# A change to a kernel

A Trainium2 kernel in raw Bass. Each change is traced through the code before it is run; then its result is given, and at the end why.

## The inputs

From the reference program:

~~~python
kernel_name = 'mk_xattn_ffn_d1_seqx_r4_190d19'
~~~

The reference program's inputs, by name, type and shape:

~~~text
x: float32 [16, 256, 256]
ctx_1024: float32 [16, 256, 256]
L0_xattn_Wq: float32 [256, 16, 64]
L0_xattn_bq: float32 [16, 64]
L0_xattn_Wk: float32 [256, 16, 64]
L0_xattn_bk: float32 [16, 64]
L0_xattn_Wv: float32 [256, 16, 64]
L0_xattn_bv: float32 [16, 64]
L0_xattn_Wo: float32 [16, 64, 256]
L0_xattn_bo: float32 [256]
L0_ffn_wq: float32 [256, 256]
L0_ffn_bq: float32 [256]
L0_ffn_wk: float32 [256, 256]
L0_ffn_bk: float32 [256]
L0_ffn_wv: float32 [256, 256]
L0_ffn_bv: float32 [256]
L0_ffn_wo: float32 [256, 256]
L0_ffn_bo: float32 [256]
L0_ffn_ln1_g: float32 [256]
L0_ffn_ln1_b: float32 [256]
L0_ffn_ln2_g: float32 [256]
L0_ffn_ln2_b: float32 [256]
L0_ffn_wr: float32 [256, 8]
L0_ffn_w1: float32 [8, 256, 1024]
L0_ffn_b1: float32 [8, 1024]
L0_ffn_w2: float32 [8, 1024, 256]
L0_ffn_b2: float32 [8, 256]
~~~

## The kernel

This version passes the check below. Parts that the changes do not touch are left out, as marked.

~~~python
from contextlib import ExitStack
import concourse.bass as bass
from concourse import mybir
F32 = mybir.dt.float32
F32R = mybir.dt.float32r
BF16 = mybir.dt.bfloat16
I32 = mybir.dt.int32
U32 = mybir.dt.uint32
ALU = mybir.AluOpType
ACT = mybir.ActivationFunctionType
AX_X = mybir.AxisListType.X
P = 128
# ... lines 13 to 15 left out
def xattn_moe(nc, x, ctx, Wq, bq, Wk, bk, Wv, bv, Wo, bo, swq, sbq, swk, sbk, swv, sbv, swo, sbo,
              g1, b1n, g2, b2n, wr, w1, b1, w2, b2, out):
    B, S, D = x.shape
    _, H, HD = Wq.shape
    E, _, F = w1.shape
    T = B * S
    C = -(-T // 4)
    KD, TT = D // P, S // P
    HT = H * HD // P
    SD = D // H
    GX, GY = H // 2, H // 4
    FT = F // P
# ... lines 28 to 36 stand in the diff
    whole = ExitStack()
    with whole:
        def sem(name):
            return whole.enter_context(nc.semaphore(name))
        def psum(name):
            return whole.enter_context(nc.psum_tensor(name, [P, 512], F32))
        def keep(name, shape, dt=F32):
            return whole.enter_context(nc.sbuf_tensor(name, shape, dt))
# ... lines 45 to 47 left out
        Dn = [psum(f"dense{k}") for k in range(2)]
        ident = keep("ident", [P, P])
# ... lines 50 to 52 left out
        desc = keep("desc", [P, E])
        g2c, b2c = keep("g2c", [P, KD]), keep("b2c", [P, KD])
        part_a = ExitStack()
        def sa(name, shape, dt=F32):
            return part_a.enter_context(nc.sbuf_tensor(name, shape, dt))
        def pair(name, shape):
            return sa(name + "_hi", shape, F32R), sa(name + "_lo", shape, F32R)
        Wqs, Wks, Wvs = (pair(n, [P, KD, H * HD]) for n in ("Wq", "Wk", "Wv"))
        Wos = pair("Wo", [P, HT, D])
        swqs, swks, swvs, swos = (pair(n, [P, KD, D]) for n in ("swq", "swk", "swv", "swo"))
# ... lines 63 to 76 left out
        OY = sa("self_out_T", [P, 2, S])
        O2 = sa("O2", [P, TT, D])
        tf = sa("affine_T", [P, KD, S])
        xt, ct, tn, xb, z, zk, xk, n2 = (sa(n, [P, TT, D]) for n in
                                         ("xt", "ct", "tn", "xb", "z", "zk", "xk", "n2"))
        bo_r, sbo_r = sa("bo_r", [P, D]), sa("sbo_r", [P, D])
# ... lines 83 to 85 left out
        wrs = sa("wrs", [P, KD, E])
        NX = P // 2 + HT
        nm = sa("neg_max", [P, TT, NX])
        nmy = sa("self_neg_max", [P, TT, H])
# ... lines 90 to 95 stand in the diff
        rcx, rcy = sa("rcx", [P, TT * 2]), sa("rcy", [P, TT * 4])
        st = sa("ln_st", [P, TT, 6])
        zs, xs = ((st, sa(f"mv_{n}", [P, TT, 2]), rs) for n, rs in (("z_n1", rs_zn), ("x_n2", rs_xn)))
        stats = {"z": zs, "n1": zs, "x": xs, "n2": xs}
        R = sa("route", [P, TT, 16])
        mr = sa("masked_ranks", [P, TT, 2, E])
        eq, m1 = mr[:, 0, :, :], mr[:, 1, :, :]
        L2 = sa("L2", [P, TT, E])
        M = sa("masks", [P, TT, 2, E], BF16)
        slot, oob = L2[:, :, 0:2], L2[:, :, 2:4]
        slot_u = sa("slot_u", [P, TT, 2], U32)
        tok_i = sa("tok_i", [P, TT], I32)
        part_a.close()
        part_c = ExitStack()
        def sc(name, shape, dt=F32):
            return part_c.enter_context(nc.sbuf_tensor(name, shape, dt))
        w1s, w2s = sc("w1s", [P, KD, F]), sc("w2s", [P, FT, D])
        W1 = [(sc(f"W1h{k}", [P, KD, F], F32R), sc(f"W1l{k}", [P, KD, F], F32R)) for k in range(2)]
        W2 = [(sc(f"W2h{k}", [P, FT, D], F32R), sc(f"W2l{k}", [P, FT, D], F32R)) for k in range(2)]
        b1e = [sc(f"b1e{k}", [P, FT]) for k in range(2)]
        b2e = [sc(f"b2e{k}", [P, D]) for k in range(2)]
        Xg = [sc(f"Xg{k}", [P, 2, D]) for k in range(2)]
        XTf = sc("XTf", [P, KD, 256])
        XT = [(sc(f"XTh{k}", [P, KD, 256], F32R), sc(f"XTl{k}", [P, KD, 256], F32R)) for k in range(2)]
# ... lines 120 to 126 stand in the diff
        tabs, tabf = sc("tabs", [NI, 2, P], I32), sc("tabf", [NI, 2, P])
# ... lines 128 to 147 stand in the diff
        rs_link = {n: sem(f"rs_link_{n}") for n in ("x", "z", "n1", "n2")}
        bn_link = {n: sem(f"bn_link_{n}") for n in ("x", "z", "n1", "n2")}
        ln_done = {n: sem(f"ln_{n}") for n in ("x", "z", "n1", "n2")}
        dense_full, dense_hi, dense_free = ([sem(f"dense{k}_{n}") for k in range(2)] for n in ("full", "hi", "free"))
        scoresT_full, scoresT_exp = ([sem(f"scoresT{k}_{n}") for k in range(2)] for n in ("full", "exp"))
        scores_full, scores_free = ([sem(f"scores{k}_{n}") for k in range(2)] for n in ("full", "free"))
# ... lines 154 to 159 left out
        st_base, st_n2, st_r = sem("st_base"), sem("st_n2"), sem("st_r")
# ... lines 161 to 173 left out
        wo_stage = O[:, :, :].rearrange("p a b -> p (a b)").rearrange("p (t n) -> p t n", n=D)
        def by_row(w):
            return w.rearrange("(k p) n -> p k n", p=P)
        weight_parts = [
# ... lines 178 to 185 left out
            ((xk[:, :, :], by_row(swv)), split(xk[:, :, :], [m[:, :, :] for m in swvs])),
# ... lines 187 to 190 left out
        def first(b, n=1):
            return isinstance(b, int) and b < n
        def hold(eng, s, value):
            eng.wait_ge(s, value)
            if not isinstance(value, int):
                eng.nop(nofuse=True)
# ... lines 197 to 205 left out
        LOOP, LOOP_END = 4, B - 3
# ... lines 207 to 291 left out
        def pe_qk(pe, i, kind, n):
# ... lines 293 to 296 left out
            if n == 0:
                pe.wait_ge(*is_free("T0" if kind == "q" else "T1", i))
                if first(b):
                    pe.wait_ge(w_lo, 1 if kind == "q" else 2)
# ... lines 301 to 327 left out
        def pe_Y1(pe, i, t):
# ... lines 329 to 336 left out
            for q in range(TT):
                for s in range(2):
                    rows = slice(64 * s, 64 * s + 3 * SD)
# ... lines 340 to 381 left out
        def pe_Y2(pe, i, u):
# ... lines 383 to 390 left out
            for j in range(2):
                for s in range(2):
                    rows = slice(64 * s, 64 * s + 3 * SD + 1)
# ... lines 394 to 491 left out
        def pe_P3aT(pe, i):
# ... lines 493 to 497 left out
            pe_transpose_in(pe, O2, dense("P3aT")).then_inc(dense_full[dbank["P3aT"]], 1)
# ... lines 499 to 514 left out
        def pe_logits(pe, i):
# ... lines 516 to 519 left out
            for t in range(TT):
                for k in range(KD):
                    last = pe.matmul(dense("logits")[:, t * E:(t + 1) * E], tf[:, k, t * P:(t + 1) * P], wrs[:, k, :],
# ... lines 523 to 539 left out
        def pe_biases(pe):
# ... lines 541 to 543 left out
            for t in range(HT):
                pe.matmul(Op[1][:, 0:D], bvc[:, t:t + 1].to_broadcast([P, P]), wo_stage[:, t, :],
                          start=t == 0, stop=t == HT - 1)
            for t in range(KD):
                last = pe.matmul(Op[1][:, D:2 * D], sbvc[:, t:t + 1].to_broadcast([P, P]), n2[:, t, :],
                                 start=t == 0, stop=t == KD - 1)
            last.then_inc(bias_full, 1)
        cnt_full, idsT_full = sem("cnt_full"), sem("idsT_full")
        xt_hi, pool_link, vx_ones, pool_b2, ld_tab2 = (sem(n) for n in (
            "xt_hi", "pool_link", "vx_ones", "pool_b2", "ld_tab2"))
        ld_b1, ld_b2 = [sem(f"ld_b1_{k}") for k in range(2)], [sem(f"ld_b2_{k}") for k in range(2)]
        cx_full, m1_full, m2_full = sem("cx_full"), sem("m1_full"), sem("m2_full")
        xt_ready, relu_done, h_hi, h_ready, y_ready = (sem(n) for n in (
# ... lines 557 to 573 stand in the diff
            body(0)
            with eng.Fori(1, NG // 8 - 1) as j:
                body(j)
            body(NG // 8 - 1)
        def c_T(pe, j, k):
# ... lines 579 to 582 left out
            if not (first(j) and k == 0):
                pe.wait_ge(xtf_ready, g)
            for q in range(2):
                for d in range(KD):
                    last = pe.transpose(bank(TB)[:, d, q * P:(q + 1) * P], Xg[r][:, q, d * P:(d + 1) * P], ident[:, :])
            last.then_inc(cx_full, 1)
        def c_M1(pe, j, k):
# ... lines 590 to 593 left out
            for c in range(4):
                if not (first(j) and k == 0):
# ... lines 596 to 602 left out
        def c_M2(pe, j, k):
            g, e2, r = j * 8 + k, (k // 4) % 2, k % 2
            pe.wait_ge(h_ready, g * 4 + 4)
            if not (first(j) and k < 2):
                pe.wait_ge(y_ready, g - 1)
# ... lines 608 to 613 left out
        def _(pe):
# ... lines 615 to 732 left out
            iterations(pe, body)
            for k in range(2):
                pe.wait_ge(dense_free[k], D_USE[k].total())
# ... lines 736 to 742 stand in the diff
                    if k < 7 or not (isinstance(j, int) and j == NG // 8 - 1):
                        c_T(pe, j, k + 1) if k < 7 else c_T(pe, j + 1, 0)
                    c_M1(pe, j, k)
                    if k or not first(j):
                        c_M2(pe, j, k - 1)
            groups(pe, body_c)
            c_M2(pe, NG // 8 - 1, 7)
        @blk.scalar
        def _(act):
            def split_hi(tensors):
                for n in tensors:
                    act.wait_ge(ld_w[n], 16)
                    for src, h, _ in weight_parts[n][1]:
                        last = act.activation(h, src, ACT.Copy)
                    last.then_inc(w_hi, 1)
            def T(i, n):
                b, job = i + 1, f"T{n}"
# ... lines 760 to 763 left out
            def qk(i, kind, n):
                b, job = i + 1, f"{kind}{n}"
# ... lines 766 to 768 left out
                dst, bias = (QT, bqc) if kind == "q" else (KT, bkc)
# ... lines 770 to 791 left out
            def x_exp(i, p):
                if not has(i):
                    return
                for s in range(2):
                    act.wait_ge(scoresT_full[s], ST_USE.upto(f"X{p}", i))
                    wait_some(act, x2_av, i * H + 2 * p - 1 + s if not first(i) or p else 0)
# ... lines 798 to 806 left out
            def y_out_T(i, g):
# ... lines 808 to 814 left out
                act.activation(OY[:, g % 2, :], Op[1][:, 0:S], ACT.Copy).then_inc(oy_out, 1)
# ... lines 816 to 969 left out
            act.wait_ge(ids_ready, 1)
# ... lines 971 to 975 left out
            act.activation(bb[2][:, :], bb[2][:, :], ACT.Exp).then_inc(exb, 1)
# ... lines 977 to 985 left out
        def _(dve):
# ... lines 987 to 989 left out
            dve.tensor_tensor(pick_x[:, :], ident[:, 0:HT], ident[:, 64:64 + HT], ALU.add).then_inc(consts, 1)
# ... lines 991 to 996 left out
            def ln_stats(n, src, b):
                st, mv, _ = stats[n]
# ... lines 999 to 1005 left out
            def ln_apply(n, src, dst, b):
                _, mv, rs = stats[n]
# ... lines 1008 to 1080 left out
            def xnorm(i, g):
# ... lines 1082 to 1089 left out
                dve.tensor_tensor(O[:, :, g * 2 * HD:(g + 1) * 2 * HD].rearrange("p q (a c) -> p q a c", a=2),
                                  o[:, :, :, 0:HD], r.unsqueeze(3).to_broadcast([P, TT, 2, HD]),
                                  ALU.mult).then_inc(xo_norm, 1)
            def ynorm(i, g):
# ... lines 1094 to 1104 left out
                dve.tensor_tensor(O2[:, :, g * 4 * SD:(g + 1) * 4 * SD].rearrange("p q (a c) -> p q a c", a=4),
                                  o[:, :, :, 0:SD], r.unsqueeze(3).to_broadcast([P, TT, 4, SD]),
                                  ALU.mult).then_inc(dense_free[dbank[job]], 1)
# ... lines 1108 to 1153 left out
            def over(ap, n=TT):
                return ap.unsqueeze(2).to_broadcast([P, n, E])
            def router(b, part):
# ... lines 1157 to 1159 left out
                L = R[:, :, 0:E]
                if part == 0:
                    dve.wait_ge(*is_full("logits", b + 3))
                    if not first(b):
                        dve.wait_ge(st_r, b * 16)
                    dve.tensor_copy(R[:, :, 0:E], dense("logits")[:, 0:TT * E].rearrange("p (t e) -> p t e", e=E))\
# ... lines 1166 to 1169 left out
                    link(dve.tensor_tensor(m1[:, :, :], eq[:, :, :], each(desc[:, :]), ALU.mult))
                elif part == 1:
                    link(dve.tensor_reduce(R[:, :, 10], m1[:, :, :], AX_X, ALU.max))
                    link(dve.tensor_tensor(m1[:, :, :], each(desc[:, :]), over(R[:, :, 10]), ALU.is_equal))
                    link(dve.scalar_tensor_tensor(L2[:, :, :], m1[:, :, :], -3.0e38, L, ALU.mult, ALU.add))
                elif part == 2:
                    link(dve.tensor_reduce(R[:, :, 13], L2[:, :, :], AX_X, ALU.max))
                    link(dve.tensor_tensor(eq[:, :, :], L2[:, :, :], over(R[:, :, 13]), ALU.is_equal))
                    link(dve.tensor_tensor(L2[:, :, :], eq[:, :, :], each(desc[:, :]), ALU.mult))
# ... lines 1179 to 1183 left out
            def ranks(b, part):
# ... lines 1185 to 1187 left out
                if part == 0:
                    dve.wait_ge(*is_full("ranks", b + 3))
                    dve.wait_ge(masks_ready, b + 1)
                    dve.tensor_tensor(mr[:, :, :, :], dense("ranks")[:, 0:32].rearrange("p (t a e) -> p t a e", t=TT, a=2),
                                      M[:, :, :, :], ALU.mult).then_inc(dense_free[dbank["ranks"]], 1)
                    link(dve.tensor_tensor(macc[:, :], macc[:, :], M[:, 0, :, :].rearrange("p a e -> p (a e)"),
                                           ALU.add))
                    dve.tensor_tensor(macc[:, :], macc[:, :], M[:, 1, :, :].rearrange("p a e -> p (a e)"), ALU.add)\
                       .then_inc(macc_ready, 1)
                    dve.wait_ge(*is_free("ranks", b + 3))
                    link(dve.tensor_reduce(R[:, :, 8:10], mr[:, :, :, :], AX_X, ALU.add))
                elif part == 1:
                    link(dve.tensor_scalar(slot[:, :, :], R[:, :, 10:12], -float(C), float(E * C), ALU.mult, ALU.add))
                    link(dve.tensor_tensor(slot[:, :, 0], slot[:, :, 0], R[:, :, 8], ALU.add))
                    link(dve.scalar_tensor_tensor(slot[:, :, 1], slot[:, :, 1], float(C - 1), R[:, :, 9],
                                                  ALU.add, ALU.subtract))
                else:
                    link(dve.tensor_scalar(oob[:, :, :], R[:, :, 8:10], float(C), FAR, ALU.is_ge, ALU.mult))
                    link(dve.tensor_tensor(slot[:, :, :], slot[:, :, :], oob[:, :, :], ALU.add))
                    if not first(b):
                        dve.wait_ge(scattered, b * 64)
                    link(dve.tensor_copy(tok_i[:, :], tok_f[:, :]))
                    link(dve.tensor_scalar(tok_f[:, :], tok_f[:, :], float(S), None, ALU.add))
# ... lines 1211 to 1213 left out
            lnx_apply(0)
            split_lo([0])
            T_lo(-1, 0)
            T_lo(-1, 1)
            split_lo([1])
            dve.wait_ge(ld_small, 16 * SMALL)
            for s in zeroed:
                dve.wait_ge(s, 16)
            lnx_stats(1)
            qk_lo(-1, "q", 0)
            qk_lo(-1, "k", 0)
            lnx_apply(1)
# ... lines 1226 to 1240 left out
            def body(i):
                lnz_stats(i - 1)
                T_lo(i, 0)
                if first(i):
                    split_lo([3])
                    dve.wait_ge(bias_full, 1)
                    dve.tensor_tensor(bo_r[:, :], Op[1][:, 0:D], bo_r[:, :], ALU.add)
                    dve.tensor_tensor(sbo_r[:, :], Op[1][:, D:2 * D], sbo_r[:, :], ALU.add).then_inc(bias_ready, 1)
# ... lines 1249 to 1268 left out
                if first(i):
# ... lines 1270 to 1317 left out
            link(dve.tensor_copy(cnt[:, :], Dn[1][:, 0:16]))
            link(dve.tensor_copy(tabf[:, :, :], tabs[:, :, :]))
            link(dve.tensor_scalar(spos_i[:, :], spos_i[:, :], C - 1, None, ALU.bitwise_and))
            link(dve.tensor_copy(spos[:, :], spos_i[:, :]))
            link(dve.tensor_tensor(own_e[:, :], own_e[:, :], cnt[0:NI, 0:E], ALU.mult))
            link(dve.tensor_reduce(cnt_own[:, :], own_e[:, :], AX_X, ALU.add))
# ... lines 1324 to 1332 stand in the diff
                r1, r2, f1, f2, v1, v2 = (Rv[:, :, c] for c in range(8, 14))
                dve.tensor_tensor(ex[:, :, :], Rv[:, :, 0:E], over(v1, NT), ALU.subtract).then_inc(exb_in, 1)
                dve.tensor_tensor(bb[2][:, :], v2, v1, ALU.subtract).then_inc(exb_in, 1)
                dve.wait_ge(exb, 2)
                link(dve.tensor_reduce(bb[0][:, :], ex[:, :, :], AX_X, ALU.add))
                link(dve.reciprocal(bb[1][:, :], bb[0][:, :]))
                link(dve.tensor_tensor(bb[2][:, :], bb[2][:, :], bb[1][:, :], ALU.mult))
                link(dve.tensor_tensor(ex[:, :, :], each(desc[:, :], NT), over(f2, NT), ALU.is_equal))
                link(dve.tensor_tensor(ex[:, :, :], ex[:, :, :], each(cnt[:, 0:E], NT), ALU.mult))
                link(dve.tensor_reduce(bb[3][:, :], ex[:, :, :], AX_X, ALU.add))
                link(dve.tensor_tensor(bb[3][:, :], bb[3][:, :], r2, ALU.add))
                link(dve.scalar_tensor_tensor(bb[4][:, :], r1, float(C), bb[1][:, :], ALU.is_lt, ALU.mult))
                link(dve.scalar_tensor_tensor(bb[5][:, :], bb[3][:, :], float(C), bb[2][:, :], ALU.is_lt, ALU.mult))
# ... lines 1346 to 1359 stand in the diff
                dve.wait_ge(we_hi, e * 2 + 1)
                dve.tensor_tensor(W1[e2][1][:, :, :], w1s[:, :, :], f32(W1[e2][0][:, :, :]),
                                  ALU.subtract).then_inc(we_lo, 1)
                dve.wait_ge(we_hi, e * 2 + 2)
                dve.tensor_tensor(W2[e2][1][:, :, :], w2s[:, :, :], f32(W2[e2][0][:, :, :]),
                                  ALU.subtract).then_inc(we_lo, 1)
            def xt_split(j, k):
                g, r = j * 8 + k, k % 2
                dve.wait_ge(xtf_ready, g + 1)
                if not (first(j) and k < 2):
# ... lines 1370 to 1372 left out
                dve.tensor_tensor(XT[r][1][:, :, :], XTf[:, :, :], f32(XT[r][0][:, :, :]),
                                  ALU.subtract).then_inc(xt_ready, 1)
            def hid_lo(j, k):
                g = j * 8 + k
                for c in range(4):
                    dve.wait_ge(h_hi, g * 4 + c + 1)
                    o = slice(2 * c, 2 * c + 2)
                    dve.tensor_tensor(HT_[k % 2][1][:, o, :], hid[c % 2][:, :, :], f32(HT_[k % 2][0][:, o, :]),
                                      ALU.subtract).then_inc(h_ready, 1)
            def y_out(j, k):
# ... lines 1383 to 1393 stand in the diff
            def body_c(j):
                for k in range(8):
                    if k % 4 == 1 and not (k == 5 and isinstance(j, int) and j == NG // 8 - 1):
                        weights(j * 2 + k // 4 + 1, 1 - k // 4)
                    if k < 7 or not (isinstance(j, int) and j == NG // 8 - 1):
                        xt_split(j, k + 1) if k < 7 else xt_split(j + 1, 0)
                    hid_lo(j, k)
                    if k or not first(j):
# ... lines 1402 to 1418 stand in the diff
            def link(ins):
                n[0] += 1
                ins.then_inc(pool_link, 1)
                hold(pool, pool_link, n[0])
            link(pool.memset(ident[:, :], 0.0))
            link(pool.affine_select(out=ident[:, :], in_=ident[:, :], compare_op=ALU.not_equal, fill=1.0, base=0,
                                    pattern=[[-1, P]], channel_multiplier=1))
            pool.memset(neghalf[:, :], -0.5).then_inc(pool_consts, 1)
            pool.wait_ge(pool_consts, 1)
            def rsqrt(name, b):
                _, mv, rs = stats[name]
                hold(pool, mv_done[name], b + 1)
                pool.tensor_scalar(rs[:, :], mv[:, :, 1], EPS, None, ALU.add).then_inc(rs_link[name], 1)
                hold(pool, rs_link[name], b + 1)
                pool.tensor_tensor(rs[:, :], rs[:, :], neghalf[:, :], ALU.pow).then_inc(rs_done[name], 1)
            def both(ap):
                return ap[:, :].unsqueeze(1).to_broadcast([P, TT, D])
            rsqrt("x", 0)
            link(pool.memset(upper[:, :], 1.0))
            link(pool.affine_select(out=upper[:, :], in_=upper[:, :], compare_op=ALU.is_gt, fill=0.0, base=0,
                                    pattern=[[1, P]], channel_multiplier=-1))
# ... lines 1440 to 1442 left out
            few = nm[:, 0, 0:E].bitcast(I32)
            link(pool.iota(few, pattern=[[-1, E]], base=E, channel_multiplier=0))
            link(pool.tensor_copy(desc[:, :], few))
            link(pool.memset(nm[:, :, :], 0.0))
# ... lines 1447 to 1452 stand in the diff
            pool.wait_ge(w_lo, 2)
            pool.memset(Vx[:, :, :, HD:HD + 1], 1.0).then_inc(vx_ones, 1)
            pool.wait_ge(ld_small, 16 * SMALL)
            def scatter(b):
                if not has(b):
                    return
                hold(pool, slots_ready, b + 1)
                if first(b):
                    for s in zeroed:
                        hold(pool, s, 16)
                for t in range(TT):
                    for a in range(2):
                        pool.indirect_dma_start(slot_d[a], bass.IndirectOffsetOnAxis(slot_u[:, t, a:a + 1], 0),
                                                tok_i[:, t:t + 1], None, bounds_check=E * C - 1,
                                                oob_is_err=False).then_inc(scattered, 16)
            def xb_bias(b):
                if not has(b):
                    return
                hold(pool, ld_r, b * 16 + 16)
                if first(b):
                    hold(pool, bias_ready, 1)
                pool.tensor_tensor(xb[:, :, :], xb[:, :, :], both(bo_r), ALU.add).then_inc(xb_ready, 1)
            def base(b):
                if not has(b):
                    return
                hold(pool, is_free("P3am", b + 2)[0], is_free("P3am", b + 2)[1])
                hold(pool, xk_ready, b + 1)
                pool.tensor_tensor(xk[:, :, :], zk[:, :, :], xk[:, :, :], ALU.add).then_inc(base_ready, 1)
            def keep_copies(b):
                if not has(b):
                    return
                hold(pool, ln_done["z"], b + 1)
                if not first(b):
                    hold(pool, st_base, b * 16)
                pool.tensor_copy(xk[:, :, :], xb[:, :, :]).then_inc(xk_ready, 1)
                if not first(b):
                    hold(pool, ln_done["n2"], b)
                pool.tensor_tensor(zk[:, :, :], z[:, :, :], both(sbo_r), ALU.add).then_inc(zk_ready, 1)
            def body(i):
# ... lines 1492 to 1494 left out
                base(i - 2)
# ... lines 1496 to 1500 left out
            hold(pool, ld_tab, 16)
            pool.iota(spos_i[:, :], pattern=[[1, P]], base=0, channel_multiplier=P).then_inc(pool_b, 1)
            pool.memset(own_e[:, :], 1.0).then_inc(pool_b2, 1)
            hold(pool, pool_b2, 1)
            pool.affine_select(out=own_e[:, :], in_=own_e[:, :], compare_op=ALU.is_ge, fill=0.0, base=0,
                               pattern=[[-(C // P), E]], channel_multiplier=1).then_inc(pool_b2, 1)
# ... lines 1507 to 1543 stand in the diff
                sp.dma_start(dst, src, allow_slow_non_contiguous=True).then_inc(ld_small, 16)
                count[0] += 1
            count = [0]
            def rows(a, b):
                return a[b, :, :].rearrange("(t p) d -> p t d", p=P) if isinstance(b, int) else \
                    a[bass.ds(b, 1), :, :].rearrange("a (t p) d -> p (a t) d", p=P)
            def tokens(a, b):
                return rows(a.rearrange("(b s) d -> b s d", s=S), b)
            def load_x(b):
                sp.dma_start(xt[:, :, :], rows(x, b)).then_inc(ld_x, 16)
            def load_c(b):
                sp.dma_start(ct[:, :, :], rows(ctx, b)).then_inc(ld_c, 16)
            def load_r(b):
                sp.dma_start(xb[:, :, :], rows(x, b)).then_inc(ld_r, 16)
            load_x(0)
            load_c(0)
            def load_weights(tensors):
                for n in tensors:
                    if n == 3:
                        sp.wait_ge(w_lo, 1)
                    (dst, src), _ = weight_parts[n]
# ... lines 1565 to 1574 left out
            small(wrs[:, :, :], wr.rearrange("(k p) e -> p k e", p=P))
            assert count[0] == SMALL, count[0]
            load_weights([2])
# ... lines 1578 to 1586 stand in the diff
                    return
                sp.wait_ge(scores_free[0], S_USE[0].upto("negy", i))
                for s in range(2):
                    sp.dma_start(SQ[64 * s + 3 * SD:64 * s + 3 * SD + 1, :, :].bitcast(F32),
                                 my[s * HT:(s + 1) * HT, :]).then_inc(shift_placed, 16)
            def store_qk(i):
                if not has(i - 1):
                    return
                for n, (job, pt, order) in enumerate((("P2q", q_parts, (0, 1, 0)), ("P2k", k_parts, (0, 0, 1)))):
# ... lines 1596 to 1600 left out
            def place_qk(i, t):
# ... lines 1602 to 1607 left out
                for n, dst in enumerate((SQ, SK)):
# ... lines 1609 to 1613 left out
            def body(i):
# ... lines 1615 to 1621 left out
                if has(i - 3):
                    sp.wait_ge(slots_ready, i - 2)
                    sp.dma_start(route_d[i - 3] if isinstance(i, int) else
                                 route_d[bass.ds(i - 3, 1), :, :].rearrange("a p c -> (a p) c"),
# ... lines 1626 to 1632 stand in the diff
                if has(i - 2):
                    sp.wait_ge(ln_done["n2"], i - 1)
                    sp.dma_start(tokens(n2_d, i - 2), n2[:, :, :]).then_inc(st_n2, 16)
# ... lines 1636 to 1641 left out
            for s in (st_base, st_n2, st_r):
                sp.wait_ge(s, B * 16)
            sp.wait_ge(scattered, B * 64)
            sp.wait_ge(cnt_full, 1)
            for a in range(2):
                sp.dma_start(tabs[:, a, :], slot_d[a].rearrange("(n p) a -> n (p a)", p=P))\
# ... lines 1648 to 1650 left out
            def at(a, e, pattern):
                return a[bass.ds(e, 1)].rearrange(pattern, p=P) if not isinstance(e, int) else \
                    a[e:e + 1].rearrange(pattern, p=P)
            def load_expert(e, e2):
                if not first(e):
                    sp.wait_ge(we_lo, e * 2 - 1)
                sp.dma_start(w1s[:, :, :], at(w1, e, "a (k p) f -> p (a k) f")).then_inc(ld_w1, 16)
                if not first(e):
                    sp.wait_ge(we_lo, e * 2)
                sp.dma_start(w2s[:, :, :], at(w2, e, "a (f p) d -> p (a f) d")).then_inc(ld_w2, 16)
                if not first(e, 2):
                    sp.wait_ge(y_ready, (e - 1) * 4)
                sp.dma_start(b1e[e2][:, :], at(b1, e, "a (f p) -> p (a f)"), allow_slow_non_contiguous=True)\
                    .then_inc(ld_b1[e2], 16)
# ... lines 1665 to 1699 stand in the diff
        'L0_ffn_w1', 'L0_ffn_b1', 'L0_ffn_w2', 'L0_ffn_b2']
def kernel(**inputs):
    import numpy as np
# ... lines 1703 to 1705 left out
    arrays, args = {}, []
    for name in _INS:
        a = np.ascontiguousarray(inputs[name])
# ... lines 1709 to 1715 stand in the diff
~~~

## The check

Each version is built for the chip and then run in the instruction-level simulator with its race detector on. The run must end, and the outputs must be finite and agree with the reference within bounds. A version can fail by a data race, a semaphore race, a deadlock, NaN or inf, wrong values, a read of memory that it has not written, or a refusal by the build. The simulator fills memory that was never written with NaN and refuses most reads of bytes that still belong to an earlier tile.

## Change 1, to the kernel above

~~~diff
--- before.py
+++ after.py
@@ -28,9 +28,9 @@
     XS, YS = float(HD) ** -0.5, float(SD) ** -0.5
     KEEP = 0.8
     assert S == 256 and D == 256 and HD == 64 and SD == 16 and H == 16 and E == 8 and C == 1024
-    base_d = nc.dram_tensor("base_rows", (T, D), F32).ap()
+    SPARE = 128
     n2_d = nc.dram_tensor("n2_rows", (T, D), F32).ap()
-    y_d = nc.dram_tensor("y_rows", (E * C, D), F32).ap()
+    gates_d = nc.dram_tensor("gate_rows", (T * 2, 1), F32).ap()
     route_d = nc.dram_tensor("route_rows", (B, P, TT * 16), F32).ap()
     qk_d = [nc.dram_tensor(f"self_{n}_rows", (H, 3, SD, S), F32).ap() for n in "qk"]
     slot_d = [nc.dram_tensor(f"slot_tokens_{j}", (E * C, 1), I32).ap() for j in range(2)]
@@ -90,6 +90,7 @@
         bvc, sbvc = nmy[:, 0, 0:HT], nmy[:, 0, HT:HT + KD]
         mT = sa("neg_max_T", [P, S], F32R)
         my = OY[:, 1, :]
+        spare_ids = OY[:, 0, 0:E * C // P].bitcast(I32)
         pick_x = sa("pick_x", [P, HT], F32R)
         by_tile = sa("by_tile", [P, 4, TT])
         neghalf, tok_f, rs_zn, rs_xn = (by_tile[:, k, :] for k in range(4))
@@ -120,7 +121,8 @@
         hid = [sc(f"hid{k}", [P, 2, 256]) for k in range(2)]
         HT_ = [(sc(f"Hh{k}", [P, FT, 256], F32R), sc(f"Hl{k}", [P, FT, 256], F32R)) for k in range(2)]
         ys = [sc(f"ys{k}", [P, 2, D]) for k in range(2)]
-        gi = [sc(f"gi{k}", [P, 2], U32) for k in range(2)]
+        idx = [sc(f"idx{k}", [P, 2, 3], U32) for k in range(4)]
+        slot_gate = [sc(f"slot_gate{k}", [P, 2]) for k in range(4)]
         NT = T // P
         Ra = sc("route_all", [P, B, TT, 16])
         NI = E * C // P
@@ -128,20 +130,18 @@
         spos_i, spos = sc("spos_i", [NI, P], I32), sc("spos", [NI, P])
         own_e, cnt_own = sc("own_e", [NI, E]), sc("cnt_own", [NI, 1])
         cnt = sc("cnt", [P, 2 * E])
-        ids_u = sc("ids_u", [P, NI], U32)
+        ids_all = sc("ids_all", [P, NI, 3], U32)
+        ids_2 = sc("ids_2", [P, NI])
         ex = sc("ex", [P, NT, E])
-        bb = [sc(f"bb{k}", [P, NT]) for k in range(9)]
-        gidx = [sc(f"gidx{j}", [P, NT], U32) for j in range(2)]
-        gate = [sc(f"gate{j}", [P, NT]) for j in range(2)]
-        UD = 8
-        ya = [[sc(f"ya{j}_{k}", [P, UD, D]) for k in range(2)] for j in range(2)]
-        ba = [sc(f"ba{k}", [P, UD, D]) for k in range(2)]
+        bb = [sc(f"bb{k}", [P, NT]) for k in range(8)]
+        gate = sc("gate", [P, NT, 2])
         part_c.close()
         ld_w = [sem(f"ld_wt{k}") for k in range(8)]
         ld_small, ld_x, ld_c, ld_r = sem("ld_small"), sem("ld_x"), sem("ld_c"), sem("ld_r")
         w_hi, w_lo = sem("w_hi"), sem("w_lo")
         pool_consts, pool_rest, consts = sem("pool_consts"), sem("pool_rest"), sem("consts")
-        zeroed = [sem("table0_zeroed"), sem("table1_zeroed")]
+        zeroed = [sem("table0_zeroed"), sem("table1_spare")]
+        spare_zeroed = sem("spare_zeroed")
         bias_full, bias_ready = sem("bias_full"), sem("bias_ready")
         mv_done = {n: sem(f"mv_{n}") for n in ("x", "z", "n1", "n2")}
         rs_done = {n: sem(f"rs_{n}") for n in ("x", "z", "n1", "n2")}
@@ -557,17 +557,16 @@
             "xt_ready", "relu_done", "h_hi", "h_ready", "y_ready"))
         xtf_ready = sem("xtf_ready")
         gath = [[sem(f"gathered{k}_{q}") for q in range(2)] for k in range(2)]
-        gi_ready = sem("gi_ready")
+        idx_copied = sem("idx_copied")
+        gates_stored, y_sum = sem("gates_stored"), sem("y_sum")
+        gate_gathered = [[sem(f"gate_gathered{k}_{q}") for q in range(2)] for k in range(2)]
         ld_w1, ld_w2 = sem("ld_w1"), sem("ld_w2")
         we_hi, we_lo = sem("we_hi"), sem("we_lo")
-        st_y = [sem(f"st_y{k}") for k in range(2)]
+        y_added = [sem(f"y_added{k}") for k in range(2)]
         b_link, ids_sel, ids_ready, pool_b = sem("b_link"), sem("ids_sel"), sem("ids_ready"), sem("pool_b")
         ld_route, ld_tab = sem("ld_route"), sem("ld_tab")
         exb_in, exb = sem("exb_in"), sem("exb")
         gates_ready = sem("gates_ready")
-        rows_gathered = [sem(f"rows_gathered{k}") for k in range(UD)]
-        ld_base, st_out = [sem(f"ld_base{k}") for k in range(2)], [sem(f"st_out{k}") for k in range(2)]
-        comb_mid, comb = sem("comb_mid"), sem("comb")
         NG = E * C // 256
         TB, MB, YB = Sp[0], [Sp[1], Sn[0], Sn[1], Op[0]], [Op[1], Dn[0]]
         def groups(eng, body):
@@ -736,7 +735,8 @@
             pe.wait_ge(macc_ready, B + 1)
             pe.matmul(Dn[1][:, 0:16], ones_b[:, :], macc[:, :], start=True, stop=True).then_inc(cnt_full, 1)
             pe.wait_ge(ids_sel, 1)
-            pe.transpose(Dn[0][:, 0:NI], tabf[:, 0, :], ident[0:NI, 0:NI]).then_inc(idsT_full, 1)
+            pe.transpose(Dn[0][:, 0:NI], tabf[:, 0, :], ident[0:NI, 0:NI])
+            pe.transpose(Dn[0][:, NI:2 * NI], tabf[:, 1, :], ident[0:NI, 0:NI]).then_inc(idsT_full, 1)
             c_T(pe, 0, 0)
             def body_c(j):
                 for k in range(8):
@@ -1324,9 +1324,13 @@
             link(dve.tensor_scalar(spos[:, :], spos[:, :], cnt_own[:, 0:1], None, ALU.is_lt))
             link(dve.tensor_tensor(tabf[:, 0, :], tabf[:, 0, :], tabf[:, 1, :], ALU.subtract))
             link(dve.tensor_tensor(tabf[:, 0, :], tabf[:, 0, :], spos[:, :], ALU.mult))
-            dve.tensor_tensor(tabf[:, 0, :], tabf[:, 0, :], tabf[:, 1, :], ALU.add).then_inc(ids_sel, 1)
+            link(dve.tensor_tensor(tabf[:, 0, :], tabf[:, 0, :], tabf[:, 1, :], ALU.add))
+            dve.tensor_scalar(tabf[:, 1, :], spos[:, :], -1.0, 1.0, ALU.mult, ALU.add).then_inc(ids_sel, 1)
             dve.wait_ge(idsT_full, 1)
-            dve.tensor_copy(ids_u[:, :], Dn[0][:, 0:NI]).then_inc(ids_ready, 1)
+            dve.tensor_scalar(ids_all[:, :, 0], Dn[0][:, 0:NI], float(T - 1), None, ALU.min)
+            link(dve.tensor_scalar(ids_2[:, :], Dn[0][:, 0:NI], float(T - 1), 2.0, ALU.min, ALU.mult))
+            dve.tensor_copy(ids_all[:, :, 2], Dn[0][:, 0:NI])
+            dve.tensor_tensor(ids_all[:, :, 1], ids_2[:, :], Dn[0][:, NI:2 * NI], ALU.add).then_inc(ids_ready, 1)
             def gates():
                 dve.wait_ge(ld_route, 16)
                 Rv = Ra[:, :, :, :].rearrange("p b t c -> p (b t) c")
@@ -1346,14 +1350,9 @@
                 link(dve.tensor_tensor(bb[6][:, :], bb[4][:, :], bb[5][:, :], ALU.add))
                 link(dve.tensor_scalar(bb[6][:, :], bb[6][:, :], FLT_EPS, None, ALU.max))
                 link(dve.reciprocal(bb[7][:, :], bb[6][:, :]))
-                link(dve.scalar_tensor_tensor(gate[0][:, :], bb[4][:, :], KEEP, bb[7][:, :], ALU.mult, ALU.mult))
-                link(dve.scalar_tensor_tensor(gate[1][:, :], bb[5][:, :], KEEP, bb[7][:, :], ALU.mult, ALU.mult))
-                link(dve.tensor_scalar(bb[8][:, :], r1, float(C - 1), float(E * C), ALU.min, ALU.add))
-                link(dve.scalar_tensor_tensor(bb[8][:, :], f1, -float(C), bb[8][:, :], ALU.mult, ALU.add))
-                link(dve.tensor_copy(gidx[0][:, :], bb[8][:, :]))
-                link(dve.tensor_scalar(bb[0][:, :], r2, float(C - 1), float(E * C + C - 1), ALU.min, ALU.subtract))
-                link(dve.scalar_tensor_tensor(bb[0][:, :], f2, float(C), bb[0][:, :], ALU.mult, ALU.add))
-                dve.tensor_scalar(gidx[1][:, :], bb[0][:, :], -1.0, None, ALU.mult).then_inc(gates_ready, 1)
+                dve.scalar_tensor_tensor(gate[:, :, 0], bb[4][:, :], KEEP, bb[7][:, :], ALU.mult, ALU.mult)
+                dve.scalar_tensor_tensor(gate[:, :, 1], bb[5][:, :], KEEP, bb[7][:, :], ALU.mult, ALU.mult)\
+                   .then_inc(gates_ready, 1)
                 link.per = link.n
                 link.done()
             def weights(e, e2):
@@ -1383,11 +1382,16 @@
                 g, r, e2 = j * 8 + k, k % 2, (k // 4) % 2
                 dve.wait_ge(m2_full, g + 1)
                 if not (first(j) and k < 2):
-                    dve.wait_ge(st_y[r], (j * 4 + (k - r) // 2) * 16)
+                    dve.wait_ge(y_added[r], (j * 4 + (k - r) // 2) * 32)
                 if k % 4 == 0:
                     dve.wait_ge(ld_b2[e2], (j + (k // 8)) * 16 + 16)
                 dve.tensor_tensor(ys[r][:, :, :], bank(YB[r]), b2e[e2][:, :].unsqueeze(1).to_broadcast([P, 2, D]),
-                                  ALU.add).then_inc(y_ready, 1)
+                                  ALU.add).then_inc(y_sum, 1)
+                dve.wait_ge(y_sum, g + 1)
+                for q in range(2):
+                    dve.wait_ge(gate_gathered[r][q], (j * 4 + (k - r) // 2) * 16 + 16)
+                    last = dve.tensor_scalar(ys[r][:, q, :], ys[r][:, q, :], slot_gate[k % 4][:, q:q + 1], None, ALU.mult)
+                last.then_inc(y_ready, 1)
             weights(0, 0)
             xt_split(0, 0)
             gates()
@@ -1402,17 +1406,6 @@
                         y_out(j, k - 1)
             groups(dve, body_c)
             y_out(NG // 8 - 1, 7)
-            for n in range(NT // UD):
-                dve.wait_ge(ld_base[n % 2], 16 * (n // 2 + 1))
-                for k in range(UD):
-                    dve.wait_ge(rows_gathered[k], 32 * (n + 1))
-                    c = n * UD + k
-                    for j in range(2):
-                        if j:
-                            dve.wait_ge(comb_mid, c + 1)
-                        dve.scalar_tensor_tensor(ba[n % 2][:, k, :], ya[j][n % 2][:, k, :], gate[j][:, c:c + 1],
-                                                 ba[n % 2][:, k, :], ALU.mult, ALU.add)\
-                           .then_inc((comb_mid, comb)[j], 1)
         @blk.gpsimd
         def _(pool):
             n = [0]
@@ -1447,6 +1440,9 @@
             link(pool.memset(mT[:, :].bitcast(F32), 0.0))
             link(pool.iota(tok_i[:, :], pattern=[[P, TT]], base=0, channel_multiplier=1))
             link(pool.tensor_copy(tok_f[:, :], tok_i[:, :]))
+            link(pool.memset(O2[:, :, :], 0.0))
+            link(pool.iota(spare_ids, pattern=[[1, E * C // P]], base=0, channel_multiplier=E * C // P))
+            link(pool.tensor_scalar(spare_ids, spare_ids, SPARE - 1, T, ALU.bitwise_and, ALU.bitwise_or))
             for s in range(2):
                 link(pool.memset(SK[64 * s + 32:64 * s + 64, :, :].bitcast(F32), 1.0))
             pool.memset(R[:, :, :], 0.0).then_inc(pool_rest, 1)
@@ -1507,37 +1503,52 @@
             hold(pool, pool_b2, 2)
             pool.affine_select(out=own_e[:, :], in_=own_e[:, :], compare_op=ALU.is_ge, fill=0.0, base=C // P - 1,
                                pattern=[[C // P, E]], channel_multiplier=-1).then_inc(pool_b, 2)
-            def gather(j, k):
+            def gather_x(j, k):
                 g, r = j * 8 + k, k % 2
                 if not (first(j) and k < 2):
                     hold(pool, cx_full, g - 1)
-                pool.tensor_copy(gi[r][:, :], ids_u[:, bass.ds(j * 16 + 2 * k, 2)]).then_inc(gi_ready, 1)
-                hold(pool, gi_ready, g + 1)
+                if not (first(j) and k < 4):
+                    hold(pool, y_added[r], (j * 4 + k // 2 - 1) * 32)
+                pool.tensor_copy(idx[k % 4][:, :, :], ids_all[:, bass.ds(j * 16 + 2 * k, 2), :]).then_inc(idx_copied, 1)
+                hold(pool, idx_copied, g + 1)
                 for q in range(2):
-                    pool.indirect_dma_start(Xg[r][:, q, :], None, n2_d, bass.IndirectOffsetOnAxis(gi[r][:, q:q + 1], 0),
+                    pool.indirect_dma_start(Xg[r][:, q, :], None, n2_d,
+                                            bass.IndirectOffsetOnAxis(idx[k % 4][:, q, 0:1], 0),
                                             bounds_check=T - 1, oob_is_err=False).then_inc(gath[r][q], 16)
+            def gather_gate(j, k):
+                for q in range(2):
+                    pool.indirect_dma_start(slot_gate[k % 4][:, q:q + 1], None, gates_d,
+                                            bass.IndirectOffsetOnAxis(idx[k % 4][:, q, 1:2], 0),
+                                            bounds_check=2 * T - 1, oob_is_err=False).then_inc(gate_gathered[k % 2][q], 16)
+            def add_y(j, k):
+                g, r = j * 8 + k, k % 2
+                hold(pool, y_ready, g + 1)
+                if not (first(j) and k == 0):
+                    hold(pool, y_added[1 - r], (j * 4 + (k + 1) // 2) * 32)
+                for q in range(2):
+                    pool.indirect_dma_start(out, bass.IndirectOffsetOnAxis(idx[k % 4][:, q, 2:3], 0), ys[r][:, q, :], None,
+                                            compute_op=ALU.add).then_inc(y_added[r], 16)
             hold(pool, ids_ready, 1)
-            gather(0, 0)
-            gather(0, 1)
+            gather_x(0, 0)
+            gather_x(0, 1)
+            hold(pool, gates_stored, 16)
+            hold(pool, spare_zeroed, 16)
+            hold(pool, st_base, B * 16)
             def body_c(j):
                 for k in range(8):
                     if k < 6:
-                        gather(j, k + 2)
+                        gather_x(j, k + 2)
                     elif not (isinstance(j, int) and j == NG // 8 - 1):
-                        gather(j + 1, k - 6)
+                        gather_x(j + 1, k - 6)
+                    gather_gate(j, k)
+                    if k:
+                        add_y(j, k - 1)
+                    elif not first(j):
+                        add_y(j - 1, 7)
             groups(pool, body_c)
-            for s in st_y:
-                hold(pool, s, NG // 2 * 16)
-            hold(pool, gates_ready, 1)
-            for n in range(NT // UD):
-                for k in range(UD):
-                    if n:
-                        pool.wait_ge(comb, (n - 1) * UD + k + 1)
-                    for j in range(2):
-                        pool.indirect_dma_start(ya[j][n % 2][:, k, :], None, y_d,
-                                                bass.IndirectOffsetOnAxis(gidx[j][:, n * UD + k:n * UD + k + 1], 0),
-                                                bounds_check=E * C - 1, oob_is_err=False)\
-                            .then_inc(rows_gathered[k], 16)
+            add_y(NG // 8 - 1, 7)
+            for k in range(2):
+                hold(pool, y_added[k], NG // 2 * 32)
         @blk.sync
         def _(sp):
             def small(dst, src):
@@ -1578,9 +1589,9 @@
             sp.wait_ge(ln_done["x"], 1)
             load_x(1)
             sp.wait_ge(pool_rest, 1)
-            for a in range(2):
-                sp.dma_start(slot_d[a].rearrange("(p c) a -> p (c a)", p=P),
-                             nm[:, 0, 0:E * C // P].bitcast(I32)).then_inc(zeroed[a], 16)
+            for a, ids in enumerate((nm[:, 0, 0:E * C // P].bitcast(I32), spare_ids)):
+                sp.dma_start(slot_d[a].rearrange("(p c) a -> p (c a)", p=P), ids).then_inc(zeroed[a], 16)
+            sp.dma_start(out[T:T + SPARE, :], O2[0:SPARE, 0, :]).then_inc(spare_zeroed, 16)
             load_weights(range(3, 8))
             def place_shifts(i):
                 if not has(i - 2):
@@ -1626,7 +1637,7 @@
                                  R[:, :, :].rearrange("p t c -> p (t c)")).then_inc(st_r, 16)
                 if has(i - 2):
                     sp.wait_ge(base_ready, i - 1)
-                    sp.dma_start(tokens(base_d, i - 2), xk[:, :, :]).then_inc(st_base, 16)
+                    sp.dma_start(tokens(out[0:T, :], i - 2), xk[:, :, :]).then_inc(st_base, 16)
                 if has(i + 3):
                     sp.wait_ge(ln_done["x"], i + 3)
                     load_x(i + 3)
@@ -1665,35 +1676,18 @@
                 sp.dma_start(b2e[e2][:, :], (b2[e] if isinstance(e, int) else
                                              b2[bass.ds(e, 1), :].rearrange("a d -> (a d)")).partition_broadcast(P))\
                     .then_inc(ld_b2[e2], 16)
-            def store_y(j, k):
-                g, r = j * 8 + k, k % 2
-                sp.wait_ge(y_ready, g + 1)
-                yv = y_d.rearrange("(g q p) d -> g p q d", q=2, p=P)
-                sp.dma_start(yv[bass.ds(g, 1)].rearrange("a p q d -> p (a q) d") if not isinstance(g, int) else yv[g],
-                             ys[r][:, :, :]).then_inc(st_y[r], 16)
             load_expert(0, 0)
             load_expert(1, 1)
+            sp.wait_ge(gates_ready, 1)
+            sp.dma_start(gates_d.rearrange("(c p j) a -> p c (j a)", p=P, j=2), gate[:, :, :],
+                         allow_slow_non_contiguous=True).then_inc(gates_stored, 16)
             def body_c(j):
                 for k in range(8):
-                    store_y(j, k)
                     if k % 4 == 2 and not (isinstance(j, int) and j == NG // 8 - 1):
                         load_expert(j * 2 + 2 + k // 4, k // 4)
             groups(sp, body_c)
-            def tiles(a, n):
-                return a.rearrange("(i k p) d -> i p k d", k=UD, p=P)[n]
-            def load_base(n):
-                sp.dma_start(ba[n % 2][:, :, :], tiles(base_d, n)).then_inc(ld_base[n % 2], 16)
-            load_base(0)
-            load_base(1)
-            for n in range(NT // UD):
-                sp.wait_ge(comb, (n + 1) * UD)
-                sp.dma_start(tiles(out.rearrange("b s d -> (b s) d"), n), ba[n % 2][:, :, :])\
-                    .then_inc(st_out[n % 2], 16)
-                if n + 2 < NT // UD:
-                    sp.wait_ge(st_out[n % 2], 16 * (n // 2 + 1))
-                    load_base(n + 2)
             for k in range(2):
-                sp.wait_ge(st_out[k], 16 * (NT // UD // 2))
+                sp.wait_ge(y_added[k], NG // 2 * 32)
 _INS = ['x', 'ctx_1024', 'L0_xattn_Wq', 'L0_xattn_bq', 'L0_xattn_Wk', 'L0_xattn_bk', 'L0_xattn_Wv', 'L0_xattn_bv',
         'L0_xattn_Wo', 'L0_xattn_bo', 'L0_ffn_wq', 'L0_ffn_bq', 'L0_ffn_wk', 'L0_ffn_bk', 'L0_ffn_wv', 'L0_ffn_bv',
         'L0_ffn_wo', 'L0_ffn_bo', 'L0_ffn_ln1_g', 'L0_ffn_ln1_b', 'L0_ffn_ln2_g', 'L0_ffn_ln2_b', 'L0_ffn_wr',
@@ -1709,7 +1703,8 @@
         arrays[f"in_{name}"] = a
         args.append(nc.dram_tensor(f"in_{name}", a.shape, mybir.dt.from_np(a.dtype), kind="ExternalInput").ap())
     shape = arrays["in_x"].shape
-    out = nc.dram_tensor("out_rows", shape, F32, kind="ExternalOutput").ap()
+    rows = shape[0] * shape[1]
+    out = nc.dram_tensor("out_rows", (rows + 128, shape[2]), F32, kind="ExternalOutput").ap()
     xattn_moe(nc, *args, out)
     r = run_bass_kernel_spmd(nc, [arrays], core_ids=[0])
-    return r.results[0]["out_rows"]
+    return r.results[0]["out_rows"][:rows].reshape(shape)
~~~

### Trace

1. Hunks in order.
 - DRAM: `base_d` and `y_d` go, `gates_d` (2T rows) comes, `SPARE = 128`.
 - `spare_ids` views 64 columns of `OY[:, 0]`.
 - Part C: `idx`, `slot_gate`, `ids_all`, `ids_2` and `gate` come; `ya`, `ba`, `gidx`, `gi` and `bb[8]` go.
 - Semaphores: the list `zeroed` keeps two entries and `spare_zeroed` is separate; `idx_copied`, `gates_stored`, `y_sum`, `gate_gathered` and `y_added` are new.
 - PE: a second transpose into `Dn[0][:, NI:2*NI]`.
 - DVE: id columns, gates, a scaled `y_out`; the combine loop goes.
 - Pool: memset of `O2`, spare ids, `gather_x`, `gather_gate`, `add_y`.
 - SP: tables, a store of `O2` to the spare rows of `out`, `st_base` into `out`, `gates_d` store, a shorter tail.
 - Host: `out` gains 128 rows.

2. Ids. C = 1024 and E = 8, so B = 16, T = 4096, NI = 64. `iota(spare_ids, pattern=[[1, 64]], channel_multiplier=64)` gives the slot number p*64 + c, matching `"(p c) a -> p (c a)"`. AND 127 then OR 4096 gives 4096..4223. Each aligned run of 128 slots has 128 distinct spare ids, and the last row, 4223, is inside `out`. Whether Pool accepts this bitwise pair is not stated by the Trainium skill, so no fault is shown there.

3. Table choice. A slot below `cnt_own` takes table 0, the rest table 1. `tabf[:, 1]` becomes 1 - spos, the choice bit. Column 0 is min(id, 4095), column 1 is 2*min(id, 4095) + bit, at most 8191, and column 2 is the raw id. `ids_2` is linked before its reader. The gate store `"(c p j) a -> p c (j a)"` puts token c*128+p, choice j at 2*token+j, which agrees. Numbers close.

4. PSUM and space. The two transposes write columns 0..63 and 64..127 of `Dn[0]`, with the increment on the second; the Trainium skill says matmuls complete in program order. DVE reads after `idsT_full`. Removing `ya` and `ba` takes away 48 KiB per partition and the additions are a few KiB. Space closes.

5. Does `idx[k % 4]` get overwritten while in use? For group g, `gather_x` holds `y_added[r]` at (j*4 + k//2 - 1)*32. At g = 4 that is 32, group 0 added; at j = 3, k = 5 (g = 29) it is 416, thirteen odd groups, through group 25 = g - 4. At g = 31 it is 448, through group 27. The slot's last user is always finished. Body g gathers g+2 and needs group g-2, whose add was issued in body g-1, so no cycle.

6. `slot_gate` and `gate_gathered`. Group g+2's gate gather follows `add_y` of g, which holds `y_ready` at g+1, and DVE reaches that only after waiting both gate counts of g. The increments of two groups never mix. `slot_gate[k % 4]` is rewritten at g+4, after that read. Closed.

7. `ys` and its chain. `y_out` writes `ys[r]` after 32 per earlier same-parity group; the sum increments `y_sum`, and the scaling waits for g+1. The scaling's last instruction increments `y_ready`; `add_y` holds it. For k = 0 of a later j it holds the odd count j*4*32, for k = 7 the even count (j*4+4)*32. Both equal the groups issued before. The tail waits cover 16 groups per parity at 32 each, 512. No deadlock.

8. Removed block: the wait for `st_y` and the final base loads went with `y_d`. The accumulation needs base rows landed, and `hold(pool, st_base, B * 16)` stands before the first `add_y`, as does `hold(pool, spare_zeroed, 16)`. `gates_stored` precedes every gate gather. `load_expert` still uses `y_ready`, now later than before. These close.

9. Are the two DMAs inside one `add_y` disjoint? Real tokens occur once per expert, and 256 slots lie in one expert, so they are distinct. Spare ids are 4096 + p for q = 0 and for q = 1 alike. Where position p is unfilled in both halves, both accumulate into the same spare row with no wait between them: `for q in range(2): pool.indirect_dma_start(... compute_op=ALU.add)`. The Trainium skill says an accumulating DMA holds nothing between its read and its write, and to wait for the earlier one's semaphore. The row is discarded by `[:rows]`, so values survive, but these are unordered accesses to one DRAM row, dependent on the routing.

10. `spare_ids` in `OY[:, 0]`: the table-1 store reads it and increments `zeroed[1]`, which DVE waits for in its prologue (`for s in zeroed: dve.wait_ge(s, 16)`) before its body. The ACT writer of `OY` sits in the self-attention pipeline; its printed part shows no own wait, and the preceding lines are left out. No finding.

11. `O2` gets the same question. Pool memsets it, `pool_rest` orders that before `sp.dma_start(out[T:T + SPARE, :], O2[0:SPARE, 0, :]).then_inc(spare_zeroed, 16)`. The next DVE writer is `ynorm`: `dve.tensor_tensor(O2[:, :, g * 4 * SD:...], ...)`. Does anything make DVE wait until the DMA has read `O2`? `spare_zeroed` is a new name, so the unchanged hidden lines cannot wait on it. It is not in `zeroed`. Its only wait is Pool's, after `ids_ready`, when every `ynorm` has run.

12. Could queue order close it? SP goes on to `load_weights(range(3, 8))`, and later loads are awaited by other engines. The Trainium skill says completion is not FIFO per issuing engine, and that the ordering available is the DMA's own completion semaphore. The table DMAs precede this one, so `zeroed` proves nothing about it either. The read of `O2` and the first `ynorm` write are therefore unordered on every schedule, even if by time the small store normally finishes long before.

13. Weighing. The id arithmetic, slot reuse, counts and tail hold. Two unordered pairs remain: the `O2` store against `ynorm`, certain for a detector that follows semaphores and met first, and the spare-row accumulations, met later and dependent on routing. Values would likely agree. The forecast is a data race on `O2`; the doubt is whether the detector grants order within the SP queue.

Verdict before the run: it fails with a data race (chance of passing: 27 in 100).

### Result

The version was refused by the build.

~~~text
AssertionError: tensor_scalar on nc.gpsimd: op0=bitwise_and and op1=bitwise_or must each be one of bypass, add, subtract, mult, max, min, is_equal, is_gt, is_ge, is_le, is_lt, the Pool engine's TENSOR_SCALAR op set (neuron-cc: NCC_IXCG966 "Instruction engine check failed (Pool)"; a bit-vector op pair is a Vector-engine-only form there, NCC_IBIR766). not_equal and the bit-vector ops run on nc.vector.tensor_scalar; divide, pow, mod and abs_max on neither engine's tensor_scalar
  line 1708, in kernel: xattn_moe(nc, *args, out)
  line 1409, in xattn_moe: @blk.gpsimd
  line 1445, in _: link(pool.tensor_scalar(spare_ids, spare_ids, SPARE - 1, T, ALU.bitwise_and, ALU.bitwise_or))
~~~

## Trying a fix

The build refuses line 1445, `link(pool.tensor_scalar(spare_ids, spare_ids, SPARE - 1, T, ALU.bitwise_and, ALU.bitwise_or))`, added by the change: Pool's tensor_scalar takes no bit-vector op. Step 2 left that open. The message sends such ops to Vector, where the printed `spos_i` line already uses `bitwise_and`. A repair must move the pair there and order Pool's iota, the Vector op and the table store; after `lnx_apply(0)`, `pool_rest` and a new semaphore do so. No other printed Pool call uses a bit-vector op. Two weak places that the build hid are mended as well: `ynorm` gets a wait for `spare_zeroed`, and 256 spare rows give both halves of a 256-slot group distinct ids, so the two accumulates of one `add_y` share no row.

~~~diff
--- before.py
+++ after.py
@@ -29,5 +29,5 @@
     KEEP = 0.8
     assert S == 256 and D == 256 and HD == 64 and SD == 16 and H == 16 and E == 8 and C == 1024
-    SPARE = 128
+    SPARE = 256
     n2_d = nc.dram_tensor("n2_rows", (T, D), F32).ap()
     gates_d = nc.dram_tensor("gate_rows", (T * 2, 1), F32).ap()
@@ -142,5 +142,5 @@
         pool_consts, pool_rest, consts = sem("pool_consts"), sem("pool_rest"), sem("consts")
         zeroed = [sem("table0_zeroed"), sem("table1_spare")]
-        spare_zeroed = sem("spare_zeroed")
+        spare_zeroed, spare_ready = sem("spare_zeroed"), sem("spare_ready")
         bias_full, bias_ready = sem("bias_full"), sem("bias_ready")
         mv_done = {n: sem(f"mv_{n}") for n in ("x", "z", "n1", "n2")}
@@ -1213,4 +1213,6 @@
             lnx_stats(0)
             lnx_apply(0)
+            dve.wait_ge(pool_rest, 1)
+            dve.tensor_scalar(spare_ids, spare_ids, SPARE - 1, T, ALU.bitwise_and, ALU.bitwise_or).then_inc(spare_ready, 1)
             split_lo([0])
             T_lo(-1, 0)
@@ -1220,4 +1222,5 @@
             for s in zeroed:
                 dve.wait_ge(s, 16)
+            dve.wait_ge(spare_zeroed, 16)
             lnx_stats(1)
             qk_lo(-1, "q", 0)
@@ -1443,5 +1446,4 @@
             link(pool.memset(O2[:, :, :], 0.0))
             link(pool.iota(spare_ids, pattern=[[1, E * C // P]], base=0, channel_multiplier=E * C // P))
-            link(pool.tensor_scalar(spare_ids, spare_ids, SPARE - 1, T, ALU.bitwise_and, ALU.bitwise_or))
             for s in range(2):
                 link(pool.memset(SK[64 * s + 32:64 * s + 64, :, :].bitcast(F32), 1.0))
@@ -1590,7 +1592,8 @@
             load_x(1)
             sp.wait_ge(pool_rest, 1)
+            sp.wait_ge(spare_ready, 1)
             for a, ids in enumerate((nm[:, 0, 0:E * C // P].bitcast(I32), spare_ids)):
                 sp.dma_start(slot_d[a].rearrange("(p c) a -> p (c a)", p=P), ids).then_inc(zeroed[a], 16)
-            sp.dma_start(out[T:T + SPARE, :], O2[0:SPARE, 0, :]).then_inc(spare_zeroed, 16)
+            sp.dma_start(out[T:T + SPARE, :].rearrange("(t p) d -> p t d", p=P), O2[:, :, :]).then_inc(spare_zeroed, 16)
             load_weights(range(3, 8))
             def place_shifts(i):
@@ -1705,5 +1708,5 @@
     shape = arrays["in_x"].shape
     rows = shape[0] * shape[1]
-    out = nc.dram_tensor("out_rows", (rows + 128, shape[2]), F32, kind="ExternalOutput").ap()
+    out = nc.dram_tensor("out_rows", (rows + 256, shape[2]), F32, kind="ExternalOutput").ap()
     xattn_moe(nc, *args, out)
     r = run_bass_kernel_spmd(nc, [arrays], core_ids=[0])
~~~

The bitwise pair now stands on Vector, and `spare_ready` carries it to the store. Masking with 255 gives rows 4096 to 4351, all allocated and zeroed from both halves of `O2`. The new Vector wait needs only Pool's setup, which likely depends on nothing later in Vector. Left are hidden uses of `O2` or `OY`, the detector's view of accumulates into `out`, and build rules not yet reached. A pass is more likely than not. Chance of passing: 64 in 100.

The patched version passed the check.

The run confirms that the build accepts the mask on Vector and that the handoff through `pool_rest` and `spare_ready` passes; the patched version was not run on a chip. It cures the fault. Neither the wait for `spare_zeroed` nor the 256 spare rows is proven necessary. The try said that a repair must move the pair to Vector; that is one cure, and a repair has only to keep bit-vector ops out of Pool's `tensor_scalar`. The patch also adds an order that the fault did not need: the store of table 0 now waits for Vector too. `out` grows by 128 more rows.

## Why change 1 failed

The rule comes from the builder: an op is legal only on an engine whose form of the instruction takes it, and by the message Pool's `tensor_scalar` takes bypass, add, subtract, mult, max, min and five comparisons, not bit-vector ops. Before the change both slot tables were filled from a slice of `nm` that Pool had set to zero, so no spare ids had to be computed on Pool.

On a chip. The build refuses this version, so no program exists and nothing reaches a chip.

The trace in hindsight. Step 2 went wrong. It reached the deciding line, left open whether Pool takes the pair, and closed the point as "no fault is shown there". An unanswered question was taken for legality. The printed code gave a hint: the other masking, `dve.tensor_scalar(spos_i[:, :], spos_i[:, :], C - 1, None, ALU.bitwise_and)`, is on the DVE although Pool made `spos_i` with `iota`, and the other printed Pool `tensor_scalar` uses `ALU.add`.

The verdict's failure came as a refusal, not as the data race it named. Step 11's reading, that only Pool has a printed wait on `spare_zeroed`, holds. Steps 12 and 13 overclaimed with "unordered on every schedule" and "certain". The DVE write needs only the store's read of `O2` to be over, not the whole store. Within one ring a later packet's write comes after an earlier packet's read, so a later SP load that runs on the same rings and is awaited before `ynorm` can order the pair. `load_weights(range(3, 8))` follows the store, and `split_lo([3])` stands in the first body; that its chain awaits such a load is likely, but rests on left-out lines. The patched version adds a direct wait, so its pass does not show whether one was needed.

Step 9's overlap is sound by its arithmetic for 128 spares, but that layout was never simulated. The patched version does not have it: with 256 spares, q = 0 and q = 1 of a group get different halves of the spare rows.

To carry over. When a change adds a Pool `tensor_scalar`, check each ALU op against what that engine's form accepts before tracing any ordering; bit-vector ops belong on the Vector engine, and moving one there needs a wait in and a semaphore out.
